# A change to a kernel

A Trainium2 kernel in Tile. Each change is traced through the code before it is run; then its result is given, and at the end why.

## The inputs

From the reference program:

~~~python
kernel_name = 'mk_conv_preact_d4_conv_nchw128_c5f77c'
~~~

The reference program's inputs, by name, type and shape:

~~~text
x: float32 [8, 128, 56, 56]
L0_conv_W_qkv: float32 [128, 384]
L0_conv_b_qkv: float32 [384]
L0_conv_lepe_w: float32 [128, 1, 3, 3]
L0_conv_lepe_b: float32 [128]
L0_conv_W_o: float32 [128, 128]
L0_conv_b_o: float32 [128]
L1_conv_gamma: float32 [128]
L1_conv_beta: float32 [128]
L1_conv_w_in: float32 [256, 128]
L1_conv_b_in: float32 [256]
L1_conv_w_ih: float32 [512, 256]
L1_conv_b_ih: float32 [512]
L1_conv_w_hh: float32 [512, 512]
L1_conv_b_hh: float32 [512]
L1_conv_w_out: float32 [128, 512]
L1_conv_b_out: float32 [128]
L2_conv_w3: float32 [128, 128, 3, 3]
L2_conv_w1: float32 [128, 128]
L2_conv_b: float32 [128, 128]
L3_conv_w1: float32 [128, 128, 3, 3]
L3_conv_w2: float32 [128, 128, 3, 3]
L3_conv_gamma1: float32 [128]
L3_conv_beta1: float32 [128]
L3_conv_mean1: float32 [128]
L3_conv_var1: float32 [128]
L3_conv_gamma2: float32 [128]
L3_conv_beta2: float32 [128]
L3_conv_mean2: float32 [128]
L3_conv_var2: float32 [128]
~~~

## The kernel

This version passes the check below. Parts that the changes do not touch are left out, as marked.

~~~python
import itertools
from contextlib import ExitStack
import ml_dtypes
import numpy as np
import concourse.bass as bass
import concourse.tile as tile
from concourse import mybir
from concourse._compat import with_exitstack
F32 = mybir.dt.float32
I32 = mybir.dt.int32
BF16 = mybir.dt.bfloat16
U32 = mybir.dt.uint32
# ... lines 13 to 15 left out
PSUM = bass.MemoryType.PSUM
P = 128
B = 8
HW = 56
NPX = HW * HW
NW = 7
WS = 8
NWIN = NW * NW
WPX = WS * WS
BLK = NW * WPX
NBLK = NPX // BLK
TOPK = 4
QSCALE = 128.0 ** -0.5
RIN, RH = 256, 512
KI, KH = RIN // P, RH // P
PW = HW + 2
EPS = 1e-5
NCH = 17
TC = 186
LEAD = NCH * TC - NPX
WARM = 56
CL = P // 4
# ... lines 38 to 40 left out
def conv_stack_kernel(ctx: ExitStack, tc: tile.TileContext, a: dict, out: bass.AP):
    nc = tc.nc
    const = ctx.enter_context(tc.tile_pool(name="const", bufs=1))
    xpool = ctx.enter_context(tc.tile_pool(name="x", bufs=1))
    small = ctx.enter_context(tc.tile_pool(name="small", bufs=2))
    dram = ctx.enter_context(tc.tile_pool(name="dram", bufs=1, space=bass.MemoryType.DRAM))
    X = xpool.tile([P, B, NPX], F32, name="X")
    xkeep = dram.tile([B, P, NPX], F32, name="xkeep")
    def load_const(name, shape, pool=None):
        t = (pool or const).tile(shape, F32, name=f"c_{name}", tag=f"c_{name}")
        nc.scalar.dma_start(t, a[name])
        return t
    def load_x(b, lo, hi, engine):
        cols = slice(lo * BLK, hi * BLK)
        engine.dma_start(X[:, b, cols], a["x"][b][:, cols])
    for lo, hi in ((0, 2), (2, 4), (4, 6), (6, 7)):
# ... lines 57 to 63 stand in the diff
    nc.vector.memset(eps, EPS)
    def inv_std(var, n, name):
        sd = small.tile([P, n], F32, name=f"sd_{name}", tag=f"sd{n}")
        nc.scalar.activation(sd, var, AF.Sqrt, bias=eps)
        r = small.tile([P, n], F32, name=f"r_{name}", tag=f"r{n}")
        nc.vector.reciprocal(r, sd)
        return sd, r
    def channel_stats(b, mv, name):
        st = small.tile([P, NBLK, 6], F32, name=f"st_{name}", tag="st")
        for i in range(NBLK):
            nc.vector.bn_stats(st[:, i, :], X[:, b, i * BLK : (i + 1) * BLK])
        nc.vector.bn_aggr(mv, st.rearrange("p i s -> p (i s)"))
    def group_stats(mean, var, n, psum, tag, name):
        pm = psum.tile([P, n], F32, name=f"pm_{name}", tag=tag)
        nc.tensor.matmul(pm, gavg, mean, start=True, stop=True)
        gm = small.tile([P, n], F32, name=f"gm_{name}", tag=f"gm{n}")
        nc.vector.tensor_copy(gm, pm)
        d = small.tile([P, n], F32, name=f"d_{name}", tag=f"d{n}")
        nc.vector.tensor_sub(d, mean, gm)
        e = small.tile([P, n], F32, name=f"e_{name}", tag=f"e{n}")
        nc.vector.tensor_mul(e, d, d)
        nc.vector.tensor_add(e, e, var)
        pv = psum.tile([P, n], F32, name=f"pv_{name}", tag=tag)
        nc.tensor.matmul(pv, gavg, e, start=True, stop=True)
        return gm, d, pv
    def group_norm(b, psum, tag, name, mv=None):
        if mv is None:
            mv = small.tile([P, 2], F32, name=f"mv_{name}", tag="mv")
            channel_stats(b, mv, name)
        gm, _, pv = group_stats(mv[:, 0:1], mv[:, 1:2], 1, psum, tag, name)
        _, r = inv_std(pv, 1, name)
        return gm, r
    keep = ctx.enter_context(tc.tile_pool(name="keep", bufs=1))
    broken = keep.tile([1, 1], I32, name="broken")
    bg = keep.tile([P, KH], F32, name="bg")
    held = keep.tile([P, KH * (NCH - 1) * B // 16], F32, name="held")
    between = ExitStack()
    samp = between.enter_context(tc.tile_pool(name="samp", bufs=2))
    with ExitStack() as l0:
        c0 = l0.enter_context(tc.tile_pool(name="c0", bufs=1))
        strip = l0.enter_context(tc.tile_pool(name="strip", bufs=2))
        win = l0.enter_context(tc.tile_pool(name="win", bufs=2))
        ps_s = l0.enter_context(tc.tile_pool(name="ps_s", bufs=1, space=PSUM))
        ps_t = l0.enter_context(tc.tile_pool(name="ps_t", bufs=1, space=PSUM))
        def load(name, shape, src, engine, dtype=F32):
# ... lines 109 to 115 left out
        for lo, hi in ((0, 4), (4, 7)):
# ... lines 117 to 127 left out
        RING = 6
        ring = c0.tile([P, 4 * RING + 1, P], F32, name="ring", tag="ring")
# ... lines 130 to 145 left out
        qs, ks, selrs, v3s, lepes, os_, st1, norms = {}, {}, {}, {}, {}, {}, {}, {}
# ... lines 147 to 151 left out
        def psum(shape, name, dtype=F32):
            pool, tag = begun[-1] if begun else next(banks)
            return pool.tile(shape, dtype, name=name, tag=tag)
        def store(wait, engine, dst, src):
# ... lines 156 to 159 left out
        def measure(b):
            st = norms[b] = {}
            mv = small.tile([P, 2], F32, name=f"mv0_{b}", tag="mv0", bufs=3)
            stt = small.tile([P, NBLK, 6], F32, name=f"st0_{b}", tag="st0", bufs=3)
            def stats(i):
                nc.vector.bn_stats(stt[:, i, :], X[:, b, i * BLK : (i + 1) * BLK])
                if i == NBLK - 1:
                    nc.vector.bn_aggr(mv, stt.rearrange("p i s -> p (i s)"))
            def mean_mm():
                st["pm"] = psum([P, 1], f"pm0_{b}")
                nc.tensor.matmul(st["pm"], gavg, mv[:, 0:1], start=True, stop=True)
            def mean_end():
                st["gm"] = small.tile([P, 1], F32, name=f"gm0_{b}", tag="gm0", bufs=4)
                nc.vector.tensor_copy(st["gm"], st["pm"])
                d = small.tile([P, 1], F32, name=f"d0_{b}", tag="d0")
                nc.vector.tensor_sub(d, mv[:, 0:1], st["gm"])
                st["e"] = small.tile([P, 1], F32, name=f"e0_{b}", tag="e0")
                nc.vector.tensor_mul(st["e"], d, d)
                nc.vector.tensor_add(st["e"], st["e"], mv[:, 1:2])
            def var_mm():
                st["pv"] = psum([P, 1], f"pv0_{b}")
                nc.tensor.matmul(st["pv"], gavg, st["e"], start=True, stop=True)
            def first_root():
                sd = small.tile([P, 1], F32, name="sd0", tag="sd1")
# ... lines 184 to 191 left out
                nc.vector.tensor_scalar(v, st["pv"], EPS, None, ALU.add)
# ... lines 193 to 201 left out
        def preparation(b):
            st = norms.pop(b)
            xm = samp.tile([P, NWIN], F32, name=f"xm_{b}", tag="xm", bufs=1)
            first = samp.tile([P, NWIN, WPX], F32, name="vp_first", tag="kT") if b == 0 else None
            kT = samp.tile([P, NWIN, WPX], F32, name=f"kT_{b}", tag="kT")
            ks[b] = kT
            def normalise(i, scalar=False):
                dst = xw[:, i * NW : (i + 1) * NW, :].rearrange("p j (u v) -> p j u v", v=WS)
                src = X[:, b, i * BLK : (i + 1) * BLK].rearrange("p (u j v) -> p j u v", u=WS, v=WS)
# ... lines 211 to 213 left out
                    nc.vector.tensor_scalar(dst, src, st["gm"], st["r"], ALU.subtract, ALU.mult)
# ... lines 215 to 217 left out
            def normal(i):
                normalise(i)
                sums(i)
# ... lines 221 to 351 left out
                nc.vector.scalar_tensor_tensor(X[:, b, cols], st["py"], bo, X[:, b, cols], ALU.add, ALU.add)
# ... lines 353 to 361 left out
        ET = mybir.EngineType
        known = {}
        landed = [tc.alloc_semaphore(f"landed{k}") for k in range(RING)]
# ... lines 365 to 395 left out
        def fetch(p, last=None):
            for W, t in itertools.product((2 * p, 2 * p + 1), range(TOPK)):
# ... lines 398 to 408 left out
                dma.then_inc(landed[W % RING], 16)
                tc.no_tile_sem_insts.add(dma.ins.name)
# ... lines 411 to 463 left out
        def values(p):
            s_ = pairs[p]
            flat = ring.rearrange("p s c -> p (s c)")
            for W in (2 * p, 2 * p + 1):
                nc.tensor.wait_ge(landed[W % RING], 16 * (TOPK - W % 2) * (W // RING + 1))
            po = s_["po"] = psum([P, 2, 2, WPX], f"po_{p}")
            for o in range(2):
                for h in range(2):
                    for c in range(2):
                        for g in range(4):
# ... lines 474 to 478 left out
                            tc.declare_no_dep(mm.ins, group=f"rows{2 * p + o}", reason="waits on landed")
# ... lines 480 to 482 left out
            t = s_["turned"] = win.tile([P, 2, 4, CL], F32, name=f"turned_{p}", tag="turned", bufs=1)
# ... lines 484 to 516 left out
        def job(ready, due, get, scalar=False, size=ONE, name=None, behind=()):
# ... lines 518 to 523 left out
        order.enter_context(tc.manual_schedule(engines={ET.PE, ET.Activation, ET.DVE, ET.Pool}))
        def warm(n, cols):
            t = psum([P, cols], "warm")
            zeros = vrow[0].rearrange("p u v -> p (u v)")
            for _ in range(n):
                nc.tensor.matmul(t, zeros[:, :P], zeros[:, :cols], start=True, stop=True)
# ... lines 530 to 532 left out
        stats, mean, var = made[measure, 0] = measure(0)
# ... lines 534 to 540 left out
        _, keys, image, pixels, means, route, normalise, sums = made[preparation, 0] = preparation(0)
# ... lines 542 to 630 left out
        for lo, hi, n, f in sorted(loose, key=lambda t: t[0]):
# ... lines 632 to 652 left out
        at = 2 + KI
# ... lines 654 to 670 left out
        def rest():
# ... lines 672 to 715 left out
    def warm(n, psum, tag):
        t = psum.tile([P, P], F32, name="warm", tag=tag)
        for _ in range(n):
            nc.tensor.matmul(t, gavg, gavg, start=True, stop=True)
    with ExitStack() as l1:
        c1 = l1.enter_context(tc.tile_pool(name="c1", bufs=1))
        pre = ExitStack()
        ps_1 = pre.enter_context(tc.tile_pool(name="ps_1", bufs=1, space=PSUM))
        whh, wih, win_t, wout = weights
        at = np.cumsum([0] + [n for _, n in VECTORS])
        gamma, beta, bin_, bih, bhh, bout = (vecs[:, lo:hi] for lo, hi in zip(at, at[1:]))
        borders = pre.enter_context(ExitStack())
        borders.enter_context(tc.manual_schedule(engines={mybir.EngineType.PE}))
# ... lines 729 to 735 left out
        gm, d, pv = group_stats(mean, var, B, ps_1, "pa", "l1")
        warm(14, ps_1, "pa")
        sd, r = inv_std(pv, B, "l1")
# ... lines 739 to 755 left out
        nc.scalar.activation(root, sdb, AF.Tanh)
        nc.vector.tensor_mul(rb, rb, gamma)
        scl = keep.tile([P, B], F32, name="scl")
        nc.vector.tensor_scalar(scl, r, rb, None, ALU.mult)
        pre.close()
        fast = ExitStack()
        row = fast.enter_context(tc.tile_pool(name="row", bufs=2))
        ps_r = fast.enter_context(tc.tile_pool(name="ps_r", bufs=1, space=PSUM))
        ps_a = fast.enter_context(tc.tile_pool(name="ps_a", bufs=1, space=PSUM))
        NC = NCH * B
        blocks = wih.rearrange("p k (f i c) -> p k i f c", i=2, c=P)
        mixed = c1.tile([P, 4, KH // 2, P], F32, name="mixed")
        nc.gpsimd.tensor_tensor(mixed[:, 0], blocks[:, 0, 1], blocks[:, 1, 1], ALU.add)
        nc.gpsimd.tensor_tensor(mixed[:, 1], mixed[:, 0], blocks[:, 0, 0], ALU.subtract)
        nc.gpsimd.tensor_tensor(mixed[:, 2], blocks[:, 0, 0], blocks[:, 0, 1], ALU.subtract)
        nc.gpsimd.tensor_tensor(mixed[:, 3], blocks[:, 1, 0], mixed[:, 1], ALU.subtract)
        def pieces(t):
            c = 0 if t >= LEAD else 1
            at = c * TC + t - LEAD
# ... lines 775 to 786 stand in the diff
        def known(s):
            return s - TC if s >= TC else None
        seam = row.tile([P, KH, NCH - 1, B], F32, name="seam", bufs=1)
        def centred(s):
            xn = row.tile([P, 2, NCH, B], F32, name=f"xn_{s}", tag="xn")
            for t in range(2):
                c, src = pieces(pixel(s) + t)
                if c:
                    nc.gpsimd.memset(xn[:, t, :c], 0.0)
                nc.gpsimd.tensor_tensor(
                    xn[:, t, c:], src,
                    ctr.rearrange("p (o b) -> p o b", o=1).broadcast_to((P, NCH - c, B)), ALU.subtract,
                )
                nc.gpsimd.tensor_tensor(
                    xn[:, t, c:], xn[:, t, c:],
                    scl.rearrange("p (o b) -> p o b", o=1).broadcast_to((P, NCH - c, B)), ALU.mult,
                )
            return xn
        def shrunk(s, xn):
            inp = row.tile([P, KI, 2, NC], F32, name=f"inp_{s}", tag="inp")
# ... lines 807 to 836 left out
        def gathered(s, f, q, g):
            (p1, p2, p6), (p7, p5, p3), p4 = (q[0][:, k] for k in range(3)), (q[1][:, k] for k in range(3)), q[2][:, 0]
            lo, hi = bg[:, 2 * f : 2 * f + 1], bg[:, 2 * f + 1 : 2 * f + 2]
# ... lines 840 to 848 left out
        def gates(s):
            return [row.tile([P, KH, NC], F32, name=f"g_{s + t}", tag="g", bufs=6) for t in range(2)]
# ... lines 851 to 854 left out
        def step(s, g, prev, hs):
            ps = [ps_r.tile([P, 2, NC], F32, name=f"ps_{s}_{f}", tag=f"ps{f}") for f in range(2)]
            def mm(f, ks):
# ... lines 858 to 865 left out
            def end(f, n):
                v = row.tile([P, 2, NC], F32, name=f"v_{s}_{f}", tag=f"v{f}")
                for i in range(0, 2, n):
                    to = hs[f][:, s % 2, i : i + n].rearrange("p k c b -> p k (c b)")
# ... lines 870 to 873 left out
                    nc.scalar.activation(to, x, AF.Tanh)
            if prev:
                for f in range(2):
                    mm(f, (0, 1))
            for f in range(2):
                if prev:
                    mm(f, (2, 3))
                end(f, 2 if f or known(s) is None else 1)
        def outputs(s, hs):
            po = ps_a.tile([P, 2, NCH, B], F32, name=f"po_{s}", tag="po")
            def part(ks):
                for k in ks:
                    nc.tensor.matmul(po, wout[:, k, :], hs[k // 2][:, :, k % 2], start=(k == 0), stop=(k == KH - 1))
            def end():
                part((2, 3))
                for t in range(2):
                    c, dst = pieces(pixel(s) + t)
                    nc.vector.scalar_tensor_tensor(dst, po[:, t, c:], bout, dst, ALU.add, ALU.add)
            return [lambda: part((0, 1)), end]
        with tc.manual_schedule(engines={ET.PE, ET.Activation, ET.DVE, ET.Pool}):
# ... lines 894 to 900 stand in the diff
            d, g = differences(0, inp), gates(0)
            gathered(0, 0, products(0, 0, inp, d), g)
            for s in range(0, END, 2):
                hs = [row.tile([P, 2, 2, NCH, B], F32, name=f"hs{f}_{s}", tag=f"hs{f}", bufs=3) for f in range(2)]
                more = s + 2 < FRESH
                if s >= FRESH:
                    g = [recall(s), recall(s + 1)]
                if more:
                    ahead = shrunk(s + 2, xn)
                if todo:
                    todo.pop(0)()
# ... lines 912 to 921 left out
                if todo:
                    todo.pop(0)()
                if more:
                    gathered(s + 2, 0, products(s + 2, 0, inp, d), nxt)
                step(s + 1, g[1], hs, hs)
                if pixel(s) + 2 == LEAD and s >= WARM:
# ... lines 928 to 937 stand in the diff
                if s >= WARM:
                    todo = outputs(s, hs)
                if s + 2 == WARM:
                    first = [row.tile([P, 2, 2, NCH, B], F32, name=f"first{f}", tag=f"hs{f}", bufs=3) for f in range(2)]
                    for f in range(2):
                        nc.vector.tensor_copy(first[f][:, 1, :, 1:, :], hs[f][:, 1, :, : NCH - 1, :])
                        nc.gpsimd.memset(first[f][:, 1, :, 0, :], 0.0)
                        nc.gpsimd.tensor_copy(seam[:, 2 * f : 2 * f + 2], hs[f][:, 1, :, : NCH - 1, :])
# ... lines 946 to 955 stand in the diff
        nc.gpsimd.tensor_mul(seam, seam, seam)
        nc.gpsimd.tensor_scalar(seam, seam, SEAM * SEAM, None, ALU.is_le)
        part = seam.rearrange("p k c b -> p (k c b)")
        while part.shape[1] > held.shape[1]:
            half = part.shape[1] // 2
            out_ = part[:, :half] if half > held.shape[1] else held
            nc.gpsimd.tensor_tensor(out_, part[:, :half], part[:, half:], ALU.mult)
            part = out_
        nc.scalar.activation(root, prev[1][:, 1, 1, 0, 0:1], AF.Sqrt, bias=eps, scale=0.0)
        fast.close()
    between.close()
    def convolutions(held=None):
        with ExitStack() as l2:
            c2 = l2.enter_context(tc.tile_pool(name="c2", bufs=1))
            few = l2.enter_context(tc.tile_pool(name="few", bufs=2))
            ps_g = l2.enter_context(tc.tile_pool(name="ps_g", bufs=2, space=PSUM))
            def padded(pool, name, shape):
                p = pool.tile(shape, F32, name=name, tag=name)
                if len(shape) == 3:
                    nc.gpsimd.memset(p[:, 0:PW:PW - 1, :], 0.0)
                    nc.gpsimd.memset(p[:, :, 0:PW:PW - 1], 0.0)
                else:
                    nc.gpsimd.memset(p[:, :, 0:PW:PW - 1, :], 0.0)
                return p
            pad3 = padded(c2, "pad3", [P, PW, PW])
# ... lines 981 to 994 stand in the diff
            bnv = few.tile([P, 2, 4], F32, name="bnv")
            for k in range(2):
                for v, n in enumerate(("gamma", "beta", "mean", "var")):
                    nc.sync.dma_start(
                        bnv[:, k, v : v + 1], a[f"L3_conv_{n}{k + 1}"].rearrange("(p o) -> p o", o=1)
# ... lines 1000 to 1073 stand in the diff
                nc.vector.scalar_tensor_tensor(
                    X[:, b, cols], pcs.pop(n).rearrange("p u v -> p (u v)"), bsum, X[:, b, cols], ALU.add, ALU.add
                )
            def transformed(name):
                w = pool2.tile([P, 9, P], F32, name=f"t_{name}", tag="t")
                nc.sync.dma_start(w, a[name])
                u = c2.tile([P, 3, 6, P], F32, name=f"u_{name}", tag=f"u_{name}")
# ... lines 1081 to 1083 left out
                def first():
                    dve.tensor_scalar(at[:, 0], g[:, 0], 0.25, None, ALU.mult)
                    dve.tensor_copy(at[:, 5], g[:, 2])
                return u, [
                    first,
# ... lines 1089 to 1091 left out
                    lambda: dve.scalar_tensor_tensor(at[:, 4], g[:, 2], 4.0, g[:, 0], ALU.mult, ALU.add),
                    lambda: dve.scalar_tensor_tensor(at[:, 3], g[:, 1], 2.0, at[:, 4], ALU.mult, ALU.add),
# ... lines 1094 to 1097 left out
            def batch_norms():
                for k, (sc, sh) in enumerate(bn):
                    ga, be, me, va = (bnv[:, k, v : v + 1] for v in range(4))
                    sd = few.tile([P, 1], F32, name=f"sdb{k}", tag="sdb")
# ... lines 1102 to 1117 left out
            mv3 = few.tile([P, B, 2], F32, name="mv3", bufs=1)
            st3 = few.tile([P, NBLK, 6], F32, name="st3", bufs=1)
            def stats3(b, i):
                nc.vector.bn_stats(st3[:, i, :], X[:, b, i * BLK : (i + 1) * BLK])
                if i == NBLK - 1:
                    nc.vector.bn_aggr(mv3[:, b, :], st3.rearrange("p i s -> p (i s)"))
# ... lines 1124 to 1127 left out
            def scales(gm, sd, lo, hi):
                r, off = rs[:, lo:hi], offs[:, lo:hi]
                nc.vector.reciprocal(r, sd)
                nc.vector.tensor_tensor(off, gm, r, ALU.mult)
                nc.vector.tensor_scalar(off, off, -1.0, None, ALU.mult)
                nc.vector.tensor_scalar(shs[:, lo:hi], off, bn[1][1], None, ALU.add)
# ... lines 1134 to 1138 left out
            def six(dst, src, func, bias, scale):
                rows = lambda t: t.rearrange("p k (r t) -> p k r t", t=H4)
                nc.scalar.activation(dst[:, 1:5], src, func, bias=bias, scale=scale)
                to, of = rows(dst), rows(src)
                nc.scalar.activation(to[:, 0, :, 1:], of[:, 3, :, : H4 - 1], func, bias=bias, scale=scale)
                nc.scalar.activation(to[:, 5, :, : H4 - 1], of[:, 0, :, 1:], func, bias=bias, scale=scale)
            def part3(k):
                return parts3[k % 2][:, :, : (CUT[k + 1] - CUT[k]) * H4]
            def normal3(b, k):
                cols = slice((CUT[k] - 1) * HW, (CUT[k + 1] - 1) * HW)
                six(part3(k), X[:, b, cols].rearrange("p (x k) -> p k x", k=4), AF.Identity,
# ... lines 1150 to 1211 stand in the diff
                    if (b, i) == (1, 4):
                        batch_norms()
                    if i == 0 and b in (1, 3):
                        weights.append(transformed(f"w{(b + 1) // 2}c_t"))
                    if 1 <= b <= 4 and i >= 3:
                        for f in weights[-1][1][i - 3 + 4 * ((b - 1) % 2) :][:1]:
                            f()
            (ua, _), (ub, _) = weights
            p2.close()
            c3 = l2.enter_context(tc.tile_pool(name="c3", bufs=1))
            blk = l2.enter_context(tc.tile_pool(name="blk", bufs=2))
            ps_w = l2.enter_context(tc.tile_pool(name="ps_w", bufs=6, space=PSUM))
            va = padded(c3, "va", [P, 6, PW, H4])
            vb = padded(c3, "vb", [P, 6, PW, H4])
# ... lines 1226 to 1252 left out
            def products(u, v, i, name):
                pc = []
                for pair in ((1, 3), (2, 4), (0, 5)):
                    bank = ps_w.tile([P, 2, 256], F32, name=f"{name}_{pair[0]}", tag="pw")[:, :, : RB * H4]
# ... lines 1257 to 1282 left out
            class Rest:
                def mean_mm(self):
                    self.pm = ps_g.tile([P, B - 1], F32, name="pm_rest", tag="pg")
                    nc.tensor.matmul(self.pm, gavg, mv3[:, 1:, 0], start=True, stop=True)
                def mean_end(self):
                    self.gm, self.e = (few.tile([P, B - 1], F32, name=f"{k}_rest", bufs=1) for k in "ge")
                    nc.vector.tensor_copy(self.gm, self.pm)
                    nc.vector.tensor_sub(self.e, mv3[:, 1:, 0], self.gm)
                    nc.vector.tensor_mul(self.e, self.e, self.e)
                    nc.vector.tensor_add(self.e, self.e, mv3[:, 1:, 1])
                def var_mm(self):
                    self.pv = ps_g.tile([P, B - 1], F32, name="pv_rest", tag="pg")
                    nc.tensor.matmul(self.pv, gavg, self.e, start=True, stop=True)
                def root(self):
                    sd = few.tile([P, B - 1], F32, name="sd_rest", bufs=1)
                    nc.scalar.activation(sd, self.pv, AF.Sqrt, bias=eps)
                    scales(self.gm, sd, 1, B)
# ... lines 1300 to 1306 left out
            def block(u, v, i, name, small=lambda: None, first=None):
# ... lines 1308 to 1311 left out
                if first:
                    settle(middle)
                    settle(waiting)
                    first()
# ... lines 1316 to 1318 left out
            def layer3(b, begin):
                more, rest = b + 1 < B, Rest()
                for i in range(NB):
                    name = f"pc3a_{b}_{i}"
                    small = {2: rest.mean_mm, 3: rest.var_mm}.get(i) if b == 0 else None
                    y = block(ua, va, i, name, small or (lambda: None), begin.get(i))
                    def relu(i=i, y=y, name=name):
                        mid = edges[i % 2]
                        six(mid, y, AF.Relu, bn[0][1], bn[0][0])
                        outer, inner, ends = column_sums(vb, 1 + i * RB, mid, name)
                        outer()
                        middle.append(inner)
# ... lines 1331 to 1337 stand in the diff
                        if i == 3:
                            behind.append(rest.root)
                for i in range(NB):
                    name = f"pc3b_{b}_{i}"
                    y = block(ub, vb, i, name)
                    def affine(i=i, y=y, name=name):
                        u = blk.tile([P, RB * H4, 4], F32, name=f"u_{name}", tag="u")
                        flat, cols = u.rearrange("p x k -> p (x k)"), slice(i * RB * HW, (i + 1) * RB * HW)
                        n = 1 if more or i + 1 < NB else 2
                        def part(h):
                            x = slice(h * (RB * H4 // n), (h + 1) * (RB * H4 // n))
                            nc.scalar.activation(
                                u[:, x], y[:, :, x].rearrange("p k x -> p x k"), AF.Identity,
                                bias=shs[:, b : b + 1], scale=bn[1][0],
                            )
                        def residual(h):
                            w = flat.shape[1] // n
                            f, x = flat[:, h * w : (h + 1) * w], X[:, b, cols][:, h * w : (h + 1) * w]
                            nc.vector.scalar_tensor_tensor(f, x, rs[:, b : b + 1], f, ALU.mult, ALU.add)
                            nc.vector.scalar_tensor_tensor(f, f, 0.0, x, ALU.max, ALU.add)
                            (nc.sync, nc.scalar)[h].dma_start(out[b][:, cols][:, h * w : (h + 1) * w], f)
                        for h in range(n):
                            part(h)
                            waiting.append(lambda h=h: residual(h))
                        if more:
# ... lines 1363 to 1365 left out
                            waiting.extend((inner, ends))
                    behind.append(affine)
            with ExitStack() as order:
                if held is not None:
                    order.enter_context(tc.manual_schedule(engines={ET.PE, ET.Activation, ET.DVE, ET.Pool}))
                for k in range(2):
                    outer, inner, ends = into_va("begin", k, nc.vector, True)
# ... lines 1373 to 1379 stand in the diff
                for fs in (behind, middle, waiting):
                    settle(fs)
    convolutions(held)
    flag = nc.values_load(broken[0:1, 0:1], min_val=0, max_val=1,
                          skip_runtime_bounds_check_because="the result of a comparison")
    with tc.If(flag > 0):
        for b in range(B):
            nc.sync.dma_start(X[:, b, :], xkeep[b])
        with ExitStack() as l1:
            c1 = l1.enter_context(tc.tile_pool(name="c1b", bufs=1))
            sequential_rnn(tc, a, X, c1, *rnn_weights(nc, c1, a), bine, bg, bout, ctr, scl)
# ... lines 1391 to 1401 left out
def sequential_rnn(tc, a, X, c1, win_t, wih, whh, wout, bine, bg, bout, ctr, scl):
    nc = tc.nc
    with ExitStack() as st:
        seq = st.enter_context(tc.tile_pool(name="seq", bufs=1))
        row = st.enter_context(tc.tile_pool(name="seqrow", bufs=2))
# ... lines 1407 to 1410 left out
def _sequential_rnn(tc, a, X, c1, row, ps_r, ps_h, ps_a, win_t, wih, whh, wout, bine, bg, bout, ctr, scl):
# ... lines 1412 to 1421 left out
    RB = HW * B
# ... lines 1423 to 1459 left out
    def outputs(off, h):
        u = next(uid)
        state = {}
        def mm(k):
# ... lines 1464 to 1472 left out
    def recur(i, between):
# ... lines 1474 to 1476 left out
        for t in range(HW):
            src, at = (hs[i], t - 1) if t else (hs[1 - i], HW - 1)
# ... lines 1479 to 1485 left out
            for f in range(2):
                part = row.tile([P, RH // 2], F32, name=f"part_{u}_{t}_{f}", tag=f"part{f}")
# ... lines 1488 to 1494 left out
            while todo and (len(between) - len(todo)) * every <= t:
                todo.pop(0)()
        for step in todo:
            step()
    def row_pair(off, last):
        recur(0, gate_inputs(off + HW, xg[1]))
        recur(1, outputs(off, hs[0]) + ([] if last else gate_inputs(off + 2 * HW, xg[0])))
        for step in outputs(off + HW, hs[1]):
# ... lines 1503 to 1505 left out
    npair = HW // 2
    with tc.For_i(0, npair - 1, 1) as i:
        row_pair(i * (2 * HW), False)
    row_pair((npair - 1) * 2 * HW, True)
ORDER = np.arange(P).reshape(CL, 4).T.reshape(P)
def _layouts(inputs):
    g = {k: np.asarray(v) for k, v in inputs.items()}
    ch = np.arange(P)
# ... lines 1514 to 1519 stand in the diff
        g["L0_conv_lepe_w"].reshape(4, CL, 3, 3).transpose(1, 3, 2, 0)
    )
    a = {
        "x": g["x"][:, ORDER].reshape(B, P, NPX),
        "lepe_d": lepe.reshape(3 * CL, 3, 4, CL),
        "w_in_t": g["L1_conv_w_in"].T[ORDER],
# ... lines 1526 to 1532 stand in the diff
        "ident": np.eye(P, dtype=ml_dtypes.bfloat16),
        "gavg": (ORDER[:, None] // 4 == ORDER[None, :] // 4).astype(one) / one(4),
        "hmask": (ch[:, None] // 16 % 2 == np.arange(2)[None, :]).astype(one),
        "hsum": (ch[:, None] % 32 == np.arange(B)[None, :]).astype(one),
        "m1": (~same).astype(one),
    }
    for name in ("b_qkv", "lepe_b"):
# ... lines 1540 to 1566 left out
~~~

## The check

Each version is built for the chip and then run in the instruction-level simulator with its race detector on. The run must end, and the outputs must be finite and agree with the reference within bounds. A version can fail by a data race, a semaphore race, a deadlock, NaN or inf, wrong values, a read of memory that it has not written, or a refusal by the build. The simulator fills memory that was never written with NaN and refuses most reads of bytes that still belong to an earlier tile. Tile gives a tile its slot at its first write; tiles of one tag take their slots in the order in which the code first writes them, while other ready work may be reordered; a deadlock over slots is found when the kernel is built.

## Change 1, to the kernel above

~~~diff
--- before.py
+++ after.py
@@ -57,7 +57,7 @@
         load_x(0, lo, hi, nc.sync)
     gavg = load_const("gavg", [P, P])
     mv1 = const.tile([P, B, 2], F32, name="mv1")
-    st2 = const.tile([P, 8, 6], F32, name="st2")
+    st2 = const.tile([P, B, 8, 6], F32, name="st2")
     root = const.tile([P, 1], F32, name="root")
     vecs = const.tile([P, 14], F32, name="vecs")
     eps = const.tile([P, 1], F32, name="eps")
@@ -775,12 +775,15 @@
             return c, X[:, :, at : at + (NCH - 1 - c) * TC + 1 : TC].rearrange("p b c -> p c b")
         CHUNK = 32
         cuts = list(range(0, TC, CHUNK)) + [TC]
-        own_, rest = X[:, 0, : TC - LEAD], X[:, 0, TC - LEAD :].rearrange("p (c t) -> p c t", t=TC)
-        tiles = [rest[:, :, lo:hi] for lo, hi in zip(cuts, cuts[1:])]
-        tiles.insert(-1, own_[:, : cuts[-2] - LEAD])
-        tiles.append(own_[:, cuts[-2] - LEAD :])
-        def stats(j):
-            nc.vector.bn_stats(st2[:, j, :], tiles[j])
+        SPANS = len(cuts) + 1
+        def stats(b, j):
+            own_, rest = X[:, b, : TC - LEAD], X[:, b, TC - LEAD :].rearrange("p (c t) -> p c t", t=TC)
+            if j in (SPANS - 3, SPANS - 1):
+                part = own_[:, : cuts[-2] - LEAD] if j == SPANS - 3 else own_[:, cuts[-2] - LEAD :]
+            else:
+                k = j - (j == SPANS - 2)
+                part = rest[:, :, cuts[k] : cuts[k + 1]]
+            nc.vector.bn_stats(st2[:, b, j, :], part)
         kept = dram.tile([WARM, P, KH, NCH, B], F32, name="kept")
         def pixel(s):
             return TC - WARM + s if s < WARM else s - WARM
@@ -894,7 +897,7 @@
             END = WARM + TC
             FRESH = TC
             prev, todo = None, []
-            done = cuts[1:-1]
+            done, known_ = cuts[1:-1], []
             xn = centred(0)
             inp = shrunk(0, xn)
             xn = centred(2)
@@ -928,10 +931,12 @@
                     for f in range(2):
                         nc.gpsimd.memset(hs[f][:, 1, :, 0, :], 0.0)
                 if done and s >= WARM and pixel(s) > done[0] + 1:
-                    stats(len(cuts) - 2 - len(done))
-                    if len(done) == 1:
-                        stats(len(cuts) - 2)
+                    spans = [len(cuts) - 2 - len(done)] + [SPANS - 3] * (len(done) == 1)
+                    known_.extend((b, j) for b in range(B) for j in spans)
                     done.pop(0)
+                for b, j in known_[: 1 if len(done) else 2]:
+                    stats(b, j)
+                del known_[: 1 if len(done) else 2]
                 prev = hs
                 if more:
                     g = nxt
@@ -946,10 +951,9 @@
                     prev = first
             for part in todo:
                 part()
-            assert not done and len(tiles) <= 8
-            for j in range(len(tiles) - 2, len(tiles)):
-                stats(j)
-        known = st2[:, : len(tiles), :]
+            assert not done and not known_ and SPANS == 8
+            for j in range(SPANS - 2, SPANS):
+                stats(0, j)
         for f in range(2):
             part = seam[:, 2 * f : 2 * f + 2]
             nc.gpsimd.tensor_sub(part, prev[f][:, 1, :, : NCH - 1, :], part)
@@ -981,14 +985,13 @@
             p2 = ExitStack()
             pool2 = p2.enter_context(tc.tile_pool(name="pool2", bufs=1))
             ps_c = p2.enter_context(tc.tile_pool(name="ps_c", bufs=4, space=PSUM))
+            turned = [padded(pool2, f"turned{j}", [P, PW, PW]) for j in range(3)]
             pads = [pad3, padded(pool2, "pad2", [P, PW, PW])]
-            g3 = pool2.tile([3 * CL, 4, PW * PW], F32, name="g3")
-            w3 = pool2.tile([3 * CL, 3, 4, CL], F32, name="w3")
+            w1, m1, wm = (pool2.tile([P, P], F32, name=n) for n in ("w1", "m1", "wm"))
+            for t, n in ((w1, "w1_t"), (m1, "m1"), (wm, "w3_m")):
+                nc.sync.dma_start(t, a[n])
+            w3 = pool2.tile([P, 2, 4, CL], F32, name="w3")
             nc.sync.dma_start(w3, a["w3_c"])
-            w1 = pool2.tile([P, P], F32, name="w1")
-            nc.sync.dma_start(w1, a["w1_t"])
-            m1 = pool2.tile([P, P], F32, name="m1")
-            nc.sync.dma_start(m1, a["m1"])
             bmat = pool2.tile([P, P], F32, name="bmat")
             nc.sync.dma_start(bmat, a["L2_conv_b"])
             bsum = few.tile([P, 1], F32, name="bsum")
@@ -1000,74 +1003,113 @@
                     )
             bns = few.tile([P, 2, 2], F32, name="bns")
             bn = [(bns[:, k, 0:1], bns[:, k, 1:2]) for k in range(2)]
-            rows3 = g3.rearrange("p r (u v) -> p r u v", v=PW)
-            CH = (0, 10, 18, 34, 50, PW)
-            class Norm:
-                def __init__(self, b, name, st=None):
-                    self.b, self.name = b, name
-                    self.mv = few.tile([P, 2], F32, name=f"mv_{name}", tag="mv2", bufs=3)
-                    self.st = few.tile([P, NBLK, 6], F32, name=f"st_{name}", tag="st2") if st is None else st
-                    self.known = st is not None
-                def stats(self, i):
-                    if not self.known:
-                        nc.vector.bn_stats(self.st[:, i, :], X[:, self.b, i * BLK : (i + 1) * BLK])
-                    if i == NBLK - 1:
-                        nc.vector.bn_aggr(self.mv, self.st.rearrange("p i s -> p (i s)"))
+            gm2, rs2, of2 = (few.tile([P, B], F32, name=n, bufs=1) for n in ("gm2", "rs2", "of2"))
+            class Groups:
+                def __init__(self, mv, gm, name):
+                    self.mv, self.gm, self.name, self.n = mv, gm, name, mv.shape[1]
+                def small(self, kind):
+                    return few.tile([P, self.n], F32, name=f"{kind}_{self.name}", tag=f"{kind}_{self.name}", bufs=1)
                 def mean_mm(self):
-                    self.pm = ps_g.tile([P, 1], F32, name=f"pm_{self.name}", tag="pg")
-                    nc.tensor.matmul(self.pm, gavg, self.mv[:, 0:1], start=True, stop=True)
+                    self.pm = ps_g.tile([P, self.n], F32, name=f"pm_{self.name}", tag="pg")
+                    nc.tensor.matmul(self.pm, gavg, self.mv[:, :, 0], start=True, stop=True)
                 def mean_end(self):
-                    self.gm = few.tile([P, 1], F32, name=f"gm_{self.name}", tag="gm2")
                     nc.vector.tensor_copy(self.gm, self.pm)
-                    self.e = few.tile([P, 1], F32, name=f"e_{self.name}", tag="e2")
-                    nc.vector.tensor_sub(self.e, self.mv[:, 0:1], self.gm)
+                    self.e = self.small("e")
+                    nc.vector.tensor_sub(self.e, self.mv[:, :, 0], self.gm)
                     nc.vector.tensor_mul(self.e, self.e, self.e)
-                    nc.vector.tensor_add(self.e, self.e, self.mv[:, 1:2])
+                    nc.vector.tensor_add(self.e, self.e, self.mv[:, :, 1])
                 def var_mm(self):
-                    self.pv = ps_g.tile([P, 1], F32, name=f"pv_{self.name}", tag="pg")
+                    self.pv = ps_g.tile([P, self.n], F32, name=f"pv_{self.name}", tag="pg")
                     nc.tensor.matmul(self.pv, gavg, self.e, start=True, stop=True)
                 def root(self):
-                    self.sd = few.tile([P, 1], F32, name=f"sd_{self.name}", tag="sd2")
+                    self.sd = self.small("sd")
                     nc.scalar.activation(self.sd, self.pv, AF.Sqrt, bias=eps)
+            class Norms(Groups):
+                def __init__(self, lo, hi):
+                    self.lo, self.hi = lo, hi
+                    mv = few.tile([P, hi - lo, 2], F32, name=f"mv_l2_{lo}", tag=f"mv_l2_{lo}", bufs=1)
+                    super().__init__(mv, gm2[:, lo:hi], f"l2_{lo}")
+                def stats(self, b):
+                    if held is None:
+                        st = few.tile([P, NBLK, 6], F32, name=f"st_l2_{b}", tag="st2")
+                        for i in range(NBLK):
+                            nc.vector.bn_stats(st[:, i, :], X[:, b, i * BLK : (i + 1) * BLK])
+                    else:
+                        st = st2[:, b]
+                        for j in range(SPANS - 2, SPANS) if b else ():
+                            stats(b, j)
+                    nc.vector.bn_aggr(self.mv[:, b - self.lo], st.rearrange("p i s -> p (i s)"))
                 def invert(self):
-                    self.r = few.tile([P, 1], F32, name=f"r_{self.name}", tag="r2")
-                    nc.vector.reciprocal(self.r, self.sd)
-                def normal(self, cs):
-                    if cs[0] == 0:
-                        self.invert()
-                    lo, hi = max(CH[cs[0]], 1), min(CH[cs[-1] + 1], PW - 1)
-                    nc.vector.tensor_scalar(
-                        pads[self.b % 2][:, lo:hi, 1 : 1 + HW],
-                        X[:, self.b, (lo - 1) * HW : (hi - 1) * HW].rearrange("p (u v) -> p u v", v=HW),
-                        self.gm, self.r, ALU.subtract, ALU.mult,
-                    )
-            def spread(b, c):
-                flat = pads[b % 2].rearrange("p u v -> p (u v)")
-                lo, hi = CH[c] * PW, CH[c + 1] * PW
-                for r in range(4):
-                    for k in range(3):
-                        n = hi - lo - k
-                        dst = g3[k * CL : (k + 1) * CL, r, lo : lo + n]
-                        src = flat[r * CL : (r + 1) * CL, lo + k : lo + k + n]
-                        if r == k:
-                            nc.scalar.copy(dst, src)
-                        else:
-                            (nc.sync, nc.gpsimd)[(r + k) % 2].dma_start(dst, src)
+                    at = slice(self.lo, self.hi)
+                    nc.vector.reciprocal(rs2[:, at], self.sd)
+                    nc.vector.scalar_tensor_tensor(of2[:, at], self.gm, -1.0, rs2[:, at], ALU.mult, ALU.mult)
+            CHUNKS = ((0, 18), (18, 34), (34, 50), (50, PW))
+            BEGIN = ((0, 10), (10, 18), *CHUNKS[1:])
+            def inside(b, rows):
+                lo, hi = max(rows[0], 1), min(rows[1], PW - 1)
+                return lo, hi, X[:, b, (lo - 1) * HW : (hi - 1) * HW].rearrange("p (u v) -> p u v", v=HW)
+            def plain(b, rows, scalar=True):
+                lo, hi, x = inside(b, rows)
+                dst = pads[b % 2][:, lo:hi, 1 : 1 + HW]
+                if scalar:
+                    nc.scalar.activation(dst, x, AF.Identity, bias=of2[:, b : b + 1], scale=rs2[:, b : b + 1])
+                else:
+                    nc.vector.tensor_scalar(dst, x, gm2[:, b : b + 1], rs2[:, b : b + 1], ALU.subtract, ALU.mult)
+            def swapped(b, rows, h):
+                lo, hi, x = inside(b, rows)
+                to, of = slice(64 * h, 64 * h + 64), slice(64 - 64 * h, 128 - 64 * h)
+                nc.scalar.activation(
+                    turned[1][to, lo:hi, 1 : 1 + HW], x[of], AF.Identity,
+                    bias=of2[of, b : b + 1], scale=rs2[of, b : b + 1],
+                )
+            def shifted2(b, rows, k, direct=False):
+                lo, hi, x = inside(b, rows)
+                for j in (0, 2):
+                    c = (k + 1 + j) % 4
+                    to, of = slice(k * CL, (k + 1) * CL), slice(c * CL, (c + 1) * CL)
+                    if direct:
+                        nc.vector.tensor_scalar(
+                            turned[j][to, lo:hi, 1 : 1 + HW], x[of],
+                            gm2[of, b : b + 1], rs2[of, b : b + 1], ALU.subtract, ALU.mult,
+                        )
+                    else:
+                        (nc.sync, nc.gpsimd)[j // 2].dma_start(
+                            turned[j][to, rows[0] : rows[1], :], pads[b % 2][of, rows[0] : rows[1], :]
+                        )
             pcs = {}
-            def within(n):
-                i = n % NBLK
-                pcs[n] = ps_c.tile([P, WS, HW], F32, name=f"pc2_{n}", tag="pc")
-                for dy in range(3):
-                    for r in range(4):
-                        nc.tensor.matmul(
-                            pcs[n][r * CL : (r + 1) * CL], w3[:, dy, r, :],
-                            rows3[:, r, i * WS + dy : i * WS + dy + WS, :HW], start=(dy == 0), stop=False,
-                        )
-            def between(n):
-                b, i = divmod(n, NBLK)
-                nc.tensor.matmul(
-                    pcs[n], w1, pads[b % 2][:, 1 + i * WS : 1 + (i + 1) * WS, 1 : 1 + HW], start=False, stop=True
-                )
+            RING = [(y, x) for y in range(3) for x in range(3) if (y, x) != (1, 1)]
+            ROWS, left = 4, {}
+            DONE = [(4 * k + 2) // 3 for k in range(ROWS)]
+            def taps(t):
+                for s in range(3 * t, 3 * t + 3):
+                    for k in range(ROWS):
+                        n, part = divmod(s - 4 * k, 3)
+                        if not 0 <= n < B * NBLK:
+                            continue
+                        b, i = divmod(n, NBLK)
+                        if part == k == 0:
+                            pcs[n] = ps_c.tile([P, WS, HW], F32, name=f"pc2_{n}", tag="pc")
+                        own = slice(k * CL, (k + 1) * CL)
+                        for c in range(4):
+                            if part == 0:
+                                w, src, y, x = w1[own, c * CL : (c + 1) * CL], pads[b % 2], 1, 1
+                            else:
+                                w, (y, x) = w3[own, part - 1, c, :], RING[2 * k + part - 1]
+                                src = pads[b % 2] if c == k else turned[(c - k - 1) % 4]
+                            mm = nc.tensor.matmul(
+                                pcs[n][c * CL : (c + 1) * CL], w,
+                                src[own, i * WS + y : (i + 1) * WS + y, x : x + HW],
+                                start=(k == 0 and part == 0), stop=(k == ROWS - 1 and part == 2),
+                                skip_group_check=True,
+                            )
+                            if k and part == c == 0:
+                                tc.add_manual_dep(
+                                    mm.ins, left.pop((k - 1, n)).name,
+                                    mybir.DependencyInfo(mybir.DependencyClass.Sync, mybir.DependencyReason.DATA),
+                                    reason="another row tile adds to the bank",
+                                )
+                        if part == 2 and k < ROWS - 1:
+                            left[k, n] = mm.ins
             def add(n):
                 b, i = divmod(n, NBLK)
                 cols = slice(i * BLK, (i + 1) * BLK)
@@ -1150,62 +1192,85 @@
                     offs[:, b : b + 1], rs[:, b : b + 1])
             ET = mybir.EngineType
             weights, verdict = [], None
-            norms = [Norm(0, "l2_0", known if held is not None else None), Norm(1, "l2_1")]
+            first, second, others = Norms(0, 1), Norms(1, 2), Norms(2, B)
+            few3 = Groups(mv3[:, 0:1, :], few.tile([P, 1], F32, name="gm3", bufs=1), "l3_0")
+            LAST = B * NBLK - 4
             with ExitStack() as order:
                 if held is not None:
                     order.enter_context(tc.manual_schedule(engines={ET.PE, ET.Activation, ET.DVE, ET.Pool}))
-                for i in range(NBLK):
-                    norms[0].stats(i)
+                first.stats(0)
                 warm(8, ps_g, "pg")
-                norms[0].mean_mm()
-                norms[0].mean_end()
-                norms[0].var_mm()
+                first.mean_mm()
+                first.mean_end()
+                first.var_mm()
                 warm(26, ps_g, "pg")
-                norms[1].stats(0)
-                norms[0].root()
-                for c in range(5):
-                    norms[0].normal([c])
-                    spread(0, c)
                 nc.vector.tensor_mul(w1, w1, m1)
+                nc.vector.tensor_mul(m1, wm, m1)
+                nc.vector.tensor_sub(wm, wm, m1)
+                nc.vector.tensor_add(w1, w1, wm)
+                first.root()
+                first.invert()
+                for n, rows in enumerate(BEGIN):
+                    plain(0, rows, False)
+                    swapped(0, rows, 0)
+                    if n < 2:
+                        shifted2(0, rows, 0, True)
+                    swapped(0, rows, 1)
                 nc.vector.tensor_reduce(bsum, bmat, AX.X, ALU.add)
-                for i in range(1, NBLK):
-                    norms[1].stats(i)
-                for n in range(B * NBLK):
-                    b, i = divmod(n, NBLK)
-                    if i == 0 and b + 2 <= B:
-                        norms.append(Norm((b + 2) % B, f"l2_{b + 2}"))
-                    then = norms[b + 1]
-                    within(n)
-                    if i == 1:
-                        then.mean_mm()
-                        then.mean_end()
-                    if i == 2:
-                        then.var_mm()
-                        then.root()
-                    if n % 2:
-                        between(n - 1)
-                        between(n)
-                        add(n - 1)
+                starts = (0, 1, 2, 4, 6)
+                for _, n, k in sorted((starts[n] + k, n, k) for n in range(5) for k in range(4)):
+                    if n > 1 or k:
+                        shifted2(0, BEGIN[n], k)
+                second.stats(1)
+                for t in range(B * NBLK + ROWS):
+                    b, i = divmod(t, NBLK)
+                    taps(t)
+                    if t == 0:
+                        second.mean_mm()
+                        second.mean_end()
+                    if t == 1:
+                        second.var_mm()
+                        second.root()
+                        second.invert()
+                    if t < 6:
+                        others.stats(2 + t)
+                    if t == 6:
+                        others.mean_mm()
+                        others.mean_end()
+                    if t == 7:
+                        others.var_mm()
+                        others.root()
+                        others.invert()
+                    n = t - ROWS
+                    if n >= 0:
                         add(n)
-                    if i == 3 and b + 1 < B:
-                        then.normal([0, 1])
-                        then.normal([2])
-                        then.normal([3, 4])
-                    if b + 1 == B and i == 2:
+                    if 0 < n <= LAST:
+                        stats3(*divmod(n - 1, NBLK))
+                    for to in (b, b + 1):
+                        if not 1 <= to < B:
+                            continue
+                        at = t - NBLK * (to - 1)
+                        if 2 <= at <= 5:
+                            plain(to, CHUNKS[at - 2])
+                        for rows, i0, free in zip(CHUNKS, (0, 2, 4, 6), (2, 4, 6, 6)):
+                            for h in range(2):
+                                if at == free + DONE[2 * h + 1]:
+                                    swapped(to, rows, h)
+                            if at - free in DONE:
+                                shifted2(to, rows, DONE.index(at - free))
+                    if (b, i) == (B - 2, 3):
+                        few3.mean_mm()
+                        few3.mean_end()
+                    if (b, i) == (B - 2, 4):
+                        few3.var_mm()
+                        few3.root()
+                        scales(few3.gm, few3.sd, 0, 1)
+                    if (b, i) == (B - 1, 3):
                         for part in parts3:
                             nc.gpsimd.memset(part[:, 0, 0 :: H4], 0.0)
                             nc.gpsimd.memset(part[:, 5, H4 - 1 :: H4], 0.0)
-                    if b + 1 == B and i == 3:
-                        scales(then.gm, then.sd, 0, 1)
-                    if b + 1 == B and i in (4, 5):
+                    if b == B - 1 and i in (4, 5):
                         normal3(0, i - 4)
-                    if b + 1 < B:
-                        for c in {3: (0, 1), 4: (2,), 6: (3, 4)}.get(i, ()):
-                            spread(b + 1, c)
-                    if b + 2 <= B:
-                        norms[b + 2].stats(i)
-                    if b >= 2 and n + 1 < B * NBLK:
-                        stats3(b - 1, i)
                     if held is not None and b == 1 and i in (3, 5):
                         verdict = verdict or judge()
                         verdict[i == 5]()
@@ -1331,7 +1396,7 @@
                         waiting.append(ends)
                     behind.append(relu)
                     if b == 0:
-                        for k in {0: range(4), 1: range(4, NBLK)}.get(i, ()):
+                        for k in {0: range(LAST % NBLK, NBLK)}.get(i, ()):
                             stats3(B - 1, k)
                         if i == 2:
                             rest.mean_end()
@@ -1373,7 +1438,6 @@
                     for f in (inner, outer, ends):
                         f()
                     normal3(0, k + 2)
-                stats3(B - 2, NBLK - 1)
                 begin = {k - 2: lambda k=k: [f() for f in into_va("begin", k)] for k in (2, 3)}
                 for b in range(B):
                     layer3(b, {} if b else begin)
@@ -1514,6 +1578,7 @@
     one = np.float32
     same = ORDER[:, None] % 4 == ORDER[None, :] % 4
     conv = lambda w: w[ORDER][:, ORDER].transpose(1, 2, 3, 0).reshape(P, 9, P)
+    ring = [n for n in range(9) if n != 4]
     w3 = conv(g["L2_conv_w3"]).reshape(4, CL, 3, 3, 4, CL)
     lepe = np.zeros((3, CL, 3, 4, CL), one)
     lepe[:, np.arange(CL), :, :, np.arange(CL)] = (
@@ -1526,7 +1591,9 @@
         "w_ih_t": g["L1_conv_w_ih"].T,
         "w_hh_t": g["L1_conv_w_hh"].T,
         "w_out_t": g["L1_conv_w_out"].T[:, ORDER],
-        "w3_c": np.stack([w3[r, :, :, :, r, :] for r in range(4)]).transpose(3, 1, 2, 0, 4).reshape(3 * CL, 3, 4, CL),
+        "w3_c": np.stack([w3[r, :, :, :, r, :] for r in range(4)]).reshape(4, CL, 9, CL)[:, :, ring]
+        .reshape(4, CL, 4, 2, CL).transpose(2, 1, 3, 0, 4).reshape(P, 2, 4, CL),
+        "w3_m": conv(g["L2_conv_w3"])[:, 4],
         "w1_t": g["L2_conv_w1"].T[ORDER][:, ORDER],
         "w1c_t": conv(g["L3_conv_w1"]),
         "w2c_t": conv(g["L3_conv_w2"]),
~~~

### Trace

1. The hunks, in order.
- `st2` grows from [P, 8, 6] to [P, B, 8, 6] in `const`.
- `stats(j)` becomes `stats(b, j)`, with `SPANS = len(cuts) + 1`. `done` gains a queue `known_`, drained one or two pairs per step. The tail runs spans 6 and 7 for b = 0 only, and `known` is no longer rebound.
- Layer 2 buffers: `g3` goes; `turned` (three [P, 58, 58]), `wm` and a smaller `w3` come. `ps_c` stays at `bufs=4`.
- `Norm` becomes `Groups`/`Norms`. `spread` becomes `plain`, `swapped` and `shifted2`. `within`/`between` become `taps`, with 32x32 PE tiles and manual dependencies between row tiles.
- The driving loop becomes `for t in range(B * NBLK + ROWS)`, with `add(t - ROWS)`.
- Layer 3: `stats3` bookkeeping moves. Host layouts: `w3_c` is reshaped and `w3_m` added.

2. Does the statistics queue empty in time? `cuts` is 0, 32, 64, 96, 128, 160, 186, so there are seven entries and SPANS = 8. `done` holds five cuts. The first fires when `pixel(s) > 33`, at pixel 34 (s = 90), with j = 7 - 2 - 5 = 0, and appends eight pairs. Sixteen steps of two pixels separate consecutive cuts, and one pair per step drains eight of them. The last fires at pixel 162 (s = 218) with spans [4, 5], which is 16 pairs. `done` is then empty, so two drain per step. Steps s = 218 to 240 are 12 trips and need 8. The assertion `not known_ and SPANS == 8` holds.

3. Do the spans cover each image? LEAD = 17 * 186 - 3136 = 26. j = 0..4 take `rest` chunks 0..4, j = 5 takes `own_[:, :134]`, j = 6 gives k = 5 (160 to 186), and j = 7 takes the remaining `own_` pixels 134 to 160. b = 0 gets 6 and 7 in the tail. Other b get them in `for j in range(SPANS - 2, SPANS) if b else ()`, before `bn_aggr`. Inside the method, `stats` resolves to the enclosing function's `stats(b, j)`, because class names are not in a method's scope. Every row of `st2[:, b]` is written before aggregation on the main path.

4. Is there space? `turned` adds 3 * 58 * 58 * 4 = 40368 bytes per partition and `g3` releases 4 * 3364 * 4 = 53824. `st2` adds 7 * 192 = 1344, `wm` adds 512, and `w3` shrinks from 1536 to 1024. The pool falls; no refusal comes from here.

5. Are the operands of `taps` legal? Weight and moving operand both start at partition 32k and the output at 32c, each a quadrant start. The free size is 8 * 56 = 448 fp32 = 1792 bytes, inside one 2 KiB bank. `swapped` and `shifted2(..., True)` read and write different quadrants, each with a single tensor input whose pointer scalars lie on the input's quadrant. Nothing illegal appears.

6. Do different row tiles collide in one bank? The Trainium skill (PSUM) says row tiles of the PE may not write one bank at the same time, and that software must order them. Row k starts image block n at s = 3n + 4k. Row k - 1 ends it at s = 3n + 2 + 4(k - 1) = 3n + 4k - 2, two trips earlier. So `left.pop((k - 1, n))` always finds its entry. The Sync dependency is put on the c = 0, part = 0 matmul, the first of row k into that bank, and the later ones follow it on the PE. Row k - 1's last matmul is its last to complete, as matmuls complete in program order. This suspicion closes on `tc.add_manual_dep`.

7. Is accumulation right? `start=(k == 0 and part == 0)` fires once for each c, each in its own quadrant c of the bank. The zero region is bank x quadrant, so the four starts do not clear each other. All later matmuls add.

8. How many `pc` tiles are alive at once? `pcs[n]` is created at `part == k == 0`, that is s = 3n, and its first write follows at once. Its last matmul is row 3, part 2, at s = 3n + 12 + 2 = 3n + 14. Its reader is `add(n)`, at t = n + 4, after `taps(n + 4)`.
- t = 0: s = 0..2, n = 0 written by row 0 (slot 1).
- t = 1: s = 3, n = 1 (slot 2). s = 4: row 1 begins n = 0.
- t = 2: s = 6, n = 2 (slot 3). s = 8: row 2 begins n = 0.
- t = 3: s = 9, n = 3 (slot 4). s = 10 ends row 2 for n = 0.
- t = 4: s = 12, k = 0: `divmod(12, 3)` = (4, 0), so n = 4 asks for a fifth tile. Then k = 1 gives divmod(8, 3) = (2, 2), k = 2 gives (1, 1), and k = 3 gives (0, 0): n = 0 only now enters row 3, and it finishes at s = 14.

9. Can n = 4 get a slot? The pool is `tile_pool(name="ps_c", bufs=4, space=PSUM)` and all these tiles carry `tag="pc"`. Slots go out at first write: n = 0..3 hold all four. n = 0's slot is released after all its accessors. Those include the row 3 matmuls of s = 12..14 and the vector add in `add(0)`. Each of these is written after n = 4's first matmul, which comes first at s = 12 because k = 0 leads the inner loop.

10. Could the PE pass over the blocked matmul? The loop is under `order.enter_context(tc.manual_schedule(engines={ET.PE, ...}))` when `held is not None`, and the main call is `convolutions(held)` with a tile. PE order is then the written order. n = 4's first matmul waits for n = 0's release; that release waits for n = 0's row 3 matmuls; they stand behind n = 4's matmul on the PE. It is a cycle. `DONE` gives 0, 2, 3, 4 for the rows, so row 3 really ends in the trip where a new tile starts: five are needed.

11. Could any other line free a slot sooner? `add(n)` runs only for `n = t - ROWS >= 0`, first at t = 4 after `taps(4)`. It pops `pcs` and reads the finished sum; no earlier reader or release of n = 0 is printed. The removed code kept to four: it opened n, then closed n - 1 and n together with `between` and `add`.

12. The rest, briefly. The last trip is t = 59, s = 179: n = 55, row 3, part 2, so the count is complete. `stats3` covers blocks 0..51 with LAST = 52, and layer 3 takes `range(52 % 7, 7)` = 3..6 of image 7, so 52..55 follow. Image 0's `few3` at t = 45 comes after n - 1 = 40, past its block 6. The host `w3_c` has taps in ring order, row k holding taps 2k and 2k + 1, as `RING[2 * k + part - 1]` expects. No fault there.

13. Weighing: the row-tile ordering and the statistics close. The slot cycle of steps 8 to 10 does not depend on timing. Four slots meet five simultaneously open banks on an engine with a fixed order, first at t = 4. The build should find this as a deadlock over slots before anything runs.

Verdict before the run: it deadlocks (chance of passing: 4 in 100).

### Result

The version deadlocked.

~~~text
DeadlockException: Deadlock detected!
Tile pc2_4_47233 (needed by I-47234, InstMatmult from kernel.py::1099) is waiting for a slot of tag 'pc' of pool 'ps_c' (bufs=4); all of that tag's slots are held by pc2_0_47104, pc2_1_47127, pc2_2_47157, pc2_3_47192.
Tile t_w2c_t_48312 (needed by I-48313, InstDMACopy from kernel.py::1121) is waiting for a slot of tag 't' of pool 'pool2' (bufs=1); all of that tag's slots are held by t_w1c_t_47476.
If the tiles on a line above must be live at the same time, raise bufs= for their tag or give some of them another tag.
  line 1629, in kernel: with tile.TileContext(nc) as tc:
~~~

## Trying a fix

Steps 8 to 10 found this. I-47234 is block 4's first matmul; `pc2_0` to `pc2_3` fill all four slots of tag 'pc' before `add(0)` can run. The `t_w2c_t` line likely follows from that stall. Five slots cover the blocks that `taps` keeps open.

~~~diff
--- before.py
+++ after.py
@@ -985,5 +985,5 @@
             p2 = ExitStack()
             pool2 = p2.enter_context(tc.tile_pool(name="pool2", bufs=1))
-            ps_c = p2.enter_context(tc.tile_pool(name="ps_c", bufs=4, space=PSUM))
+            ps_c = p2.enter_context(tc.tile_pool(name="ps_c", bufs=5, space=PSUM))
             turned = [padded(pool2, f"turned{j}", [P, PW, PW]) for j in range(3)]
             pads = [pad3, padded(pool2, "pad2", [P, PW, PW])]
~~~

Block 5 first writes at s = 15, after `add(0)` stands in trip 4, so each later block finds the slot freed one trip before. Five banks plus the two of `ps_g` make seven of eight. The second message line should go too, since tag 't' keeps its earlier schedule. The remaining risk is a value or race fault in the new `turned` copies or row-tile order that the build failure hid; their printed timing checks out. Chance of passing: 85 in 100.

The patched version failed with a data race.

~~~text
PsumBankConflict: PSUM bank conflict (core 0): PE WRITE(pc2_0_47104) and the earlier PE WRITE(pc2_0_47104) both use PSUM bank 2, partitions 0-31, and nothing orders them: the earlier instruction is PE instruction #20264 and engine PE is only synchronized with PE instructions through #20229. PSUM collision: two Tensor Engine matmuls from different row tiles (stationary operands at SBUF partitions 0 and 32, tiling mode 32x32) write the same PSUM bank quadrant (partitions 0-31 and 0-31) without ordering. The PE array runs different row tiles of one tiling mode concurrently; on trn2 this is NRT error 1004 (PSUM_COLLISION) at 4 or more fp32 columns per matmul and silently wrong sums at 1-2 columns. Order the two with a semaphore wait, or put them on different banks. (neuron-cc's scheduler fences such pairs, in a pass concourse does not run; Tile serializes the accesses to each PSUM bank.)
[cut]
~~~

### A second try, on top of the first

The slot fault is gone; it hid this one, on which step 6 was wrong. Counting from `first.var_mm()` as #20229, 26 warm matmuls follow, then row 0 of `pc2_0`: its c = 0 matmul of part 2 is number 35, the earlier #20264. The later writer, at stationary partition 32, is row 1 (s = 4, c = 0). Its manual Sync edge to another PE instruction put no wait on the PE, which stays synchronized only through #20229. Rows 2 and 3 rest on the same edge. A repair that keeps the rows in one bank must supply a real wait or an explicit drain at each of the three changes of row. Another engine's read of the bank does so: it waits for row k - 1, and row k's write waits for it. This also serves the fallback, which has no manual schedule.

~~~diff
--- before.py
+++ after.py
@@ -1078,4 +1078,5 @@
                         )
             pcs = {}
+            probe = few.tile([P, 1], F32, name="probe", tag="probe", bufs=1)
             RING = [(y, x) for y in range(3) for x in range(3) if (y, x) != (1, 1)]
             ROWS, left = 4, {}
@@ -1111,4 +1112,5 @@
                         if part == 2 and k < ROWS - 1:
                             left[k, n] = mm.ins
+                            nc.vector.tensor_copy(probe, pcs[n][:, 0, 0:1])
             def add(n):
                 b, i = divmod(n, NBLK)
~~~

The copy reads all four quadrants, so it waits for row k - 1's last matmul. Every matmul of row k overwrites the element read, so the first waits for the copy. All these waits point backwards in written order, so no cycle arises; `add(n)` already separates row 3 from the next user of the bank. `probe` costs 32 bytes per partition. Risks: a simulator objection to reading an open group, or a further hidden fault in the new copies. Chance of passing: 76 in 100.

The patched version passed the check.

The patched version passed, not run on a chip, so five slots and the copies into `probe` cure both faults for the check. Each change of row now passes through the Vector queue. The manual edge stays beside the copies: the first try ran with the edge and no copies and failed, and the copies without the edge were not run. The first forecast's "printed timing checks out" was false for the row-tile order. In the second, "overwrites the element read" should be "adds to it, within its own quadrant".

## Why change 1 failed

Two rules decide the case. A tag has no more live tiles than `bufs`, and a tile keeps its slot until all its accessors are done; this comes from Tile's slot rules and the first message. Before the change, `between` and `add` closed blocks in pairs, so four slots were enough.

The second rule, from the Trainium skill (PSUM) and the second message: matmuls of different row tiles of one tiling mode that write one bank and quadrant need a real wait or an explicit drain between them. Tile leaves two TensorE accesses to one bank in queue order, and the run shows that the manual Sync edge supplied no wait here. The old matmuls into a bank all had stationary operands starting at partition 0, so no two different 32-row tiles met there.

A read by another engine works because Tile serializes two engines on one bank: the copy waits for the earlier row, and the next row waits for the copy.

On a chip. The build stops while the instructions are being ordered, so no program exists and nothing reaches a chip.

The trace in hindsight. The forecast was right, and for the real cause of the first stop. Steps 8 to 10 decided it, and they hold.

The deadlock settled the slot doubt only. Step 6 saw the row-tile hazard but closed it on `tc.add_manual_dep`, an edge between two PE matmuls, and step 13 counted that ordering as settled. Step 6 also called the gap between the end of row k - 1 and the start of row k "two trips"; it is two values of `s`, and a trip covers three. The first try's run refuted this once the build could finish. The trace should have asked whether the edge becomes a wait or remains queue order. The second run passed with a read on another engine between the rows; the other hunks passed with it, but none was tested alone.

To carry over. When a change staggers the accumulation of PSUM tiles over several loop trips under a fixed engine order, count the tiles opened up to and including the one requested before the oldest one's last reader, and compare that with `bufs` of their tag. Where different row tiles of the PE in one tiling mode write one bank and quadrant, look also for a real wait or an explicit drain between them: queue order, or an edge that yields no wait, is not enough.
